# A change to a kernel

A Trainium2 kernel in raw Bass. Each change is traced through the code before it is run; then its result is given, and at the end why.

## The inputs

From the reference program:

~~~python
kernel_name = 'mk_decoder_postln_d1_seqx_r8_9e42a9'
~~~

The reference program's inputs, by name, type and shape:

~~~text
x: float32 [8, 128, 512]
ctx_4096: float32 [8, 128, 512]
L0_attn_scales_q: float32 [4, 4096]
L0_attn_scales_k: float32 [4, 1024]
L0_attn_scales_v: float32 [4, 1024]
L0_attn_scales_o: float32 [32, 512]
L0_attn_qw_q: int32 [512, 4096]
L0_attn_qw_k: int32 [512, 1024]
L0_attn_qw_v: int32 [512, 1024]
L0_attn_qw_o: int32 [4096, 512]
L0_xattn_Wq: float32 [512, 512]
L0_xattn_bq: float32 [512]
L0_xattn_Wk: float32 [512, 512]
L0_xattn_bk: float32 [512]
L0_xattn_Wv: float32 [512, 512]
L0_xattn_bv: float32 [512]
L0_ffn_weight: float32 [512, 512]
L0_ffn_lora_A: float32 [8, 512, 16]
L0_ffn_lora_B: float32 [8, 16, 512]
L0_ffn_gw1: float32 [32, 512]
L0_ffn_gb1: float32 [32]
L0_ffn_ln_gamma: float32 [32]
L0_ffn_ln_beta: float32 [32]
L0_ffn_gw2: float32 [8, 32]
L0_ffn_gb2: float32 [8]
~~~

## The kernel

This version passes the check below. Parts that the changes do not touch are left out, as marked.

~~~python
from contextlib import ExitStack
import numpy as np
import concourse.bass as bass
from concourse import mybir
F32 = mybir.dt.float32
F32R = mybir.dt.float32r
BF16 = mybir.dt.bfloat16
I32 = mybir.dt.int32
U32 = mybir.dt.uint32
ALU = mybir.AluOpType
ACT = mybir.ActivationFunctionType
AX = mybir.AxisListType
P = 128
NB = 8
T = NB * P
D = 512
KC = D // P
NKV = 8
QPK = 4
NT = 2 + QPK
HALF = T // 2
BPH = NB // 2
# ... lines 23 to 25 left out
XH = 16
XD = D // XH
XSCALE = 1.0 / float(np.sqrt(XD))
E = 8
R = 16
ER = E * R
GH = 4 * E
CAPACITY = float(int(3.0 * T / E))
# ... lines 34 to 41 stand in the diff
ARENA = 32768
HEADS_AT = 20480
OUTS = QPK * KC
RING = 3
LAST = 2 * NKV - 1
PRODUCTS = (
# ... lines 48 to 51 left out
TURNS = "V T0 T1 T2 T3".split()
def wait(eng, sem, value):
    if isinstance(value, int) and value <= 0:
        return
    eng.wait_ge(sem, value)
def build(nc, t, out):
    with ExitStack() as ctx:
        def sb(name, shape, dt=F32):
            return ctx.enter_context(nc.sbuf_tensor(name, shape, dt))
        def sem(name):
            return ctx.enter_context(nc.semaphore(name))
# ... lines 63 to 65 left out
        late = sb("late", [P, 2 * KC * T])
        with ExitStack() as first:
            w_sb = first.enter_context(nc.sbuf_tensor("w_sb", [P, NT, KC, P], F32R))
        w_area = sb("w_area", [P, NT * KC * P])
# ... lines 70 to 77 left out
        with ExitStack() as first:
            first.enter_context(nc.sbuf_tensor("before_heads", [P, HEADS_AT], F32))
# ... lines 80 to 82 left out
        at = [0]
        def carve(*shape, base=None):
            n = int(np.prod(shape))
            if base is not None:
                at[0] = base
            a = at[0]
            at[0] += n
            assert at[0] <= ARENA, at[0]
            v = arena[:, a:a + n]
            if len(shape) == 2:
                return v.rearrange("p (a b) -> p a b", b=shape[1])
            if len(shape) == 3:
                return v.rearrange("p (a b c) -> p a b c", b=shape[1], c=shape[2])
            return v
        w_int = carve(NT * KC * P).bitcast(I32).rearrange("p (c g n) -> p c g n", c=NT, g=KC)
        wo_int = carve(QPK * D).bitcast(I32).rearrange("p (h n) -> p h n", h=QPK)
        q_t = carve(QPK, T)
        k_t = carve(T)
        v_sb = carve(NB, P)
        raw = carve(RING, HALF)
        turned = carve(2, HALF)
        raw_cos = carve(2, HALF)
        probs = carve(2, QPK, P)
        probs_t = carve(2, QPK, P)
# ... lines 107 to 113 stand in the diff
            return out_scales[:, bass.ds(OUTS * j + u, 1)]
        def y_of(half, nt):
            return y[:, half * BPH:(half + 1) * BPH, nt * P:(nt + 1) * P]
# ... lines 117 to 126 left out
        raw_first = carve(NT, HALF, base=HEADS_AT)
        turned_first = carve(len(ROPE_TILES), HALF)
        cos_first = carve(len(ROPE_TILES), HALF)
        neg_max = small[:, 0:8].rearrange("p (s h) -> p s h", s=2)
        row_sum = small[:, 16:24].rearrange("p (s h) -> p s h", s=2)
        row_inv = small[:, 24:32].rearrange("p (s h) -> p s h", s=2)
# ... lines 133 to 146 stand in the diff
        x_s = [late[:, 7936:8064], late[:, 8064:8192]]
        x_r = [small[:, 128:256], small[:, 256:384]]
        x_c = small[:, 384:512]
        x3_t = carve(KC, T, base=16384)
        late_at = [3072]
        def carve_late(*shape):
            n = int(np.prod(shape))
            v = late[:, late_at[0]:late_at[0] + n]
# ... lines 155 to 195 left out
        ps = ctx.enter_context(nc.psum_tensor("ps", [P, 8, 512], F32))
        banks = [ps[:, i, :] for i in range(8)]
        product_ps = [banks[0], banks[1], banks[2], banks[7]]
# ... lines 199 to 244 left out
        y_turned = sem("y_turned")
        y_ready = sem("y_ready")
        stored = sem("stored")
        k2_in = sem("k2_in")
        q2_in = sem("q2_in")
        ctx_in = sem("ctx_in")
# ... lines 251 to 258 left out
        normed = sem("normed")
        x_turned = sem("x_turned")
        x_t_ready = sem("x_t_ready")
        proj2_done = sem("proj2_done")
        proj2_copied = sem("proj2_copied")
        scored2 = sem("scored2")
        scores2_copied = sem("scores2_copied")
# ... lines 266 to 299 left out
        def out_by_act(u):
            return u % KC == KC - 1
        def dve_index(u):
            return DVE_TILES * (u // KC) + u % KC
        def wait_out_read(eng, p, u):
            if out_by_act(u):
                wait(eng, out_scaled, KC * p + u // KC + 1)
            else:
                wait(eng, out_added, DVE_TILES * QPK * p + dve_index(u) + 1)
# ... lines 309 to 316 left out
        def product_bank(name):
            return product_ps[PRODUCTS.index(name) % 4]
        def first_bank(u):
            return first_ps[(KC * place(0, u // KC) + u % KC) % len(first_ps)]
        def group_bank(p, u):
            if p == 0:
                return banks[first_bank(u)]
            return product_bank(f"G{u}")
        def raw_of(p, c):
            return raw_first[:, c, :] if p == 0 else raw[:, c % RING, :]
        def wait_group_read(eng, p, u):
            if u % KC == 0:
                wait(eng, act_scaled, NT * p + place(p, u // KC) + 1)
# ... lines 330 to 335 stand in the diff
            while body >= -1:
                if at < 0:
                    at, body = at + len(TURNS), body - 1
                if TURNS[at] == "V" and -1 <= body < LAST:
                    wait(nc.tensor, v_ready, body + 2)
                    return
                if TURNS[at] != "V" and body >= 0:
                    wait(nc.tensor, probs_t_ready, BPH * body + int(TURNS[at][1:]) + 1)
                    return
                at -= 1
        def wait_product_bank(f, name):
            if f == -1:
                u = int(name[1:])
                before = KC * place(0, u // KC) + u % KC - len(first_ps)
                if before >= 0:
                    wait_group_read(nc.tensor, 0, KC * FIRST_TILES[before // KC] + before % KC)
                return
            at, body = PRODUCTS.index(name) - 4, f
            while body >= 0:
                if at < 0:
                    at, body = at + len(PRODUCTS), body - 1
                    continue
                kind, u = PRODUCTS[at][0], int(PRODUCTS[at][1:])
# ... lines 359 to 367 stand in the diff
                at -= 4
            bank = (0, 1, 2, 7)[PRODUCTS.index(name) % 4]
            places = [KC * c + g for c in FIRST_TILES for g in range(KC)]
            wait_group_read(nc.tensor, 0, [u for u in places if first_bank(u) == bank][-1])
        def att_bank(b):
            return banks[6 if b % 2 == 0 else 4]
# ... lines 374 to 388 stand in the diff
            if p == 0:
                return
            if c == RING + 1:
                wait(eng, v_turned, p + 1)
            elif c >= RING:
                wait(eng, cos_done, rope_index(p, c - RING) + 1)
                wait(eng, sin_done, rope_index(p, c - RING) + 1)
            elif p > 1:
# ... lines 397 to 399 left out
        def _(sp):
            def load_x(half, g):
                sp.dma_start(x_stage[:, g, half * HALF:(half + 1) * HALF],
                             t["x_t"][:, g, half * HALF:(half + 1) * HALF]).then_inc(x_in[half][g], 16)
            def load_first_w(c):
                sp.dma_start(w_int[:, c], t["qkv"][0][:, c]).then_inc(w_first_in[c], 16)
# ... lines 406 to 409 left out
            sp.dma_start(scales[:, :], t["qkv_scales"]).then_inc(scales_in, 16)
            load_first_w(2)
            load_first_w(3)
            sp.dma_start(consts[:, :, :], t["consts"]).then_inc(consts_in, 16)
# ... lines 414 to 425 left out
            def turn(p, c):
                wait(sp, dve_scaled, summed_count(p, c))
                i = rope_index(p, c)
                if i > 1:
                    wait(sp, rotated, RT + i - 1)
                for a, b in ((0, 64), (64, 0)):
                    sp.dma_start(turned[a:a + 64, i % 2, :], raw[b:b + 64, c % RING, :]).then_inc(turned_in[i % 2], 16)
            def turn_first(c):
                wait(sp, dve_scaled, summed_count(0, c))
                i = ROPE_TILES.index(c)
                for a, b in ((0, 64), (64, 0)):
                    sp.dma_start(turned_first[a:a + 64, i, :], raw_first[b:b + 64, c, :]).then_inc(first_turned_in[i], 16)
# ... lines 438 to 448 left out
            sp.dma_start(out_scales[:, :], t["o_scales"]).then_inc(out_scales_in, 16)
            sp.dma_start(bias_qk[:, :], t["bias_qk"]).then_inc(params_in, 16)
            sp.dma_start(gw2_t[:, :], t["gw2_t"]).then_inc(params_in, 16)
            sp.dma_start(params[:, :], t["params"].partition_broadcast(P)).then_inc(params_in, 16)
            W_PIECES = [(0, 1), (2,), (3,), (4,), (5,)]
            def first_phase(j):
                for k, c in enumerate(ROPE_TILES):
# ... lines 456 to 469 stand in the diff
            sp.wait_ge(w_ready, NT * NKV)
            sp.dma_start(wk2[:, :, :], t["wk2"]).then_inc(k2_in, 16)
            first_phase(NKV - 1)
            sp.wait_ge(wo_ready, QPK * NKV)
            sp.dma_start(wq2[:, :, :], t["wq2"]).then_inc(q2_in, 16)
            sp.wait_ge(group_done, GROUPS * 2 * NKV)
            sp.dma_start(bias_v, t["bias_v"].partition_broadcast(P)).then_inc(params_in, 16)
            sp.wait_ge(out_done, OUTS * 2 * NKV)
            sp.dma_start(wv2[:, :, :], t["wv2"]).then_inc(v2_in, 16)
            sp.wait_ge(proj2_done, UNITS)
            sp.dma_start(w_main[:, :, :], t["w_main"]).then_inc(experts_in, 16)
            sp.dma_start(w_ga[:, :, :], t["w_ga"]).then_inc(experts_in, 16)
            sp.dma_start(w_b[:, :], t["w_b"]).then_inc(experts_in, 16)
            for b in range(NB):
                sp.wait_ge(normed, 2 * NB + b + 1)
                sp.dma_start(out[:, b, :], y[:, b, :]).then_inc(stored, 16)
            sp.wait_ge(stored, 16 * NB)
        @block.gpsimd
        def _(pool):
# ... lines 489 to 502 left out
            def rotate(p, c):
# ... lines 504 to 507 left out
                half = p % 2
                dst = (k_t if c == 0 else q_t[:, c - 2, :])[:, half * HALF:(half + 1) * HALF]
                nc.gpsimd.tensor_tensor(dst, raw_cos[:, i % 2, :], turned[:, i % 2, :], ALU.add).then_inc(rotated, 1)
            def add_part(p, u):
                k = KC * p + u // KC
                wait(pool, out_scaled, k + 1)
                wait(pool, part_added, k)
                dst = y_of(p % 2, u % KC)
                nc.gpsimd.tensor_tensor(dst, by_tile(out_part[:, k % 2, :]), dst, ALU.add).then_inc(part_added, 1)
            def phase(f):
                project = f < LAST
# ... lines 519 to 573 left out
            def first_total(c):
# ... lines 575 to 577 left out
                dst = (k_t if c == 0 else q_t[:, c - 2, :])[:, 0:HALF]
                nc.gpsimd.tensor_tensor(dst, cos_first[:, i, :], turned_first[:, i, :], ALU.add).then_inc(rotated, 1)
# ... lines 580 to 584 left out
            first_cos(3)
            first_total(2)
# ... lines 587 to 594 stand in the diff
            groups = 0
            def inverse_deviation(layer, first, count):
                nonlocal groups
                groups += 1
                pool.wait_ge(tile_stats, layer * NB + first + count)
                nc.gpsimd.tensor_scalar(var_eps[:, first:first + count], mean_var[:, first:first + count, 1], EPS, 1.0,
                                        ALU.add, ALU.mult).then_inc(eps_added, 1)
# ... lines 602 to 613 stand in the diff
                inverse_deviation(1, first, count)
            pool.wait_ge(gate_var, 1)
# ... lines 616 to 619 left out
        def _(act):
            def cut_x(half, g):
                act.wait_ge(x_in[half][g], 16)
                nc.scalar.activation(x_hi[:, g, half * HALF:(half + 1) * HALF],
                                     x_stage[:, g, half * HALF:(half + 1) * HALF], ACT.Copy).then_inc(x_hi_ready, 1)
# ... lines 625 to 637 left out
            def exps(n):
                s = n % 2
                wait(act, max_done, n + 1)
                wait(act, probs_turned, n - 1)
                for h in range(QPK):
                    last = nc.scalar.activation(probs[:, s, h, :], score_ps[s][:, h * P:(h + 1) * P], ACT.Exp,
                                                bias=neg_max[:, s, h:h + 1],
                                                accum_out=row_sum[:, s, h:h + 1])
                last.then_inc(exp_done, 1)
            def seed_mask(n):
                s = n % 2
                wait(act, exp_done, n - 1)
                nc.scalar.activation(score_ps[s].rearrange("p (h k) -> p h k", k=P),
                                     mask.unsqueeze(1).broadcast_to([P, QPK, P]), ACT.Copy).then_inc(mask_seeded, 1)
            def normalise(n):
                s = n % 2
                wait(act, inv_ready, n + 1)
                for h in range(QPK):
                    last = nc.scalar.activation(probs[:, s, h, :], probs[:, s, h, :], ACT.Copy, scale=row_inv[:, s, h:h + 1])
                last.then_inc(probs_ready, 1)
            def copy_probs(n):
                s = n % 2
                wait(act, probs_turned, n + 1)
                wait(act, pv_done, n - 1)
                nc.scalar.activation(probs_t[:, s, :, :].rearrange("p h q -> p (h q)"), turn_ps[:, :],
                                     ACT.Copy).then_inc(probs_t_ready, 1)
            def copy_heads(n):
                p, b = n // BPH, n % NB
                half, q = b // BPH, slice((b % BPH) * P, (b % BPH + 1) * P)
                wait(act, pv_done, n + 1)
                wait(act, out_done, OUTS * (p - 1))
                nc.scalar.activation(heads_hi[:, half, :, q], pv_ps.rearrange("p (h q) -> p h q", q=P),
                                     ACT.Copy).then_inc(heads_hi_ready, 1)
            def scale_out(p, u):
                k = KC * p + u // KC
                wait(act, out_done, OUTS * p + u + 1)
                wait(act, part_added, k - 1)
                nc.scalar.activation(out_part[:, k % 2, :], out_bank(p, u), ACT.Copy,
                                     scale=out_scale_of(p // 2, u)).then_inc(out_scaled, 1)
            def copy_v(p):
                half = p % 2
                wait(act, v_turned, p + 1)
                wait(act, pv_done, BPH * (p - 1))
                nc.scalar.activation(v_sb[:, half * BPH:(half + 1) * BPH, :].rearrange("p b d -> p (b d)"),
# ... lines 682 to 689 stand in the diff
                wait(act, out_done, OUTS * (2 * j - 1) + KC * (h + 1))
                nc.scalar.activation(wo_sb[:, h, :], wo_int[:, h, :], ACT.Copy, bias=-ZERO).then_inc(wo_ready, 1)
            def phase(f):
                n = BPH * f
# ... lines 694 to 701 stand in the diff
                def seed(s):
                    if f >= 0 and n + s < NB * NKV:
                        seed_mask(n + s)
                def norm(s):
                    if f >= 0:
                        normalise(n + s)
                def copy_turned(s):
                    if f >= 0:
                        copy_probs(n + s)
# ... lines 711 to 757 left out
            def copy_x_lo(g):
                act.wait_ge(x_cut, g + 1)
                nc.scalar.activation(x_lo[:, g, HALF:], x_cut_bank(g), ACT.Copy).then_inc(x_lo_ready, 1)
# ... lines 761 to 784 left out
            phase(0)
            act.wait_ge(out_scales_in, 16)
# ... lines 787 to 808 stand in the diff
                nc.scalar.activation(xs[:, SLOT[b], :], xs[:, SLOT[b], :], ACT.Exp, scale=XSCALE).then_inc(exp2_done, 1)
            def seed_bias(b):
                i = 4 * KC + b
                wait(act, proj2_copied, i - 2)
# ... lines 813 to 850 stand in the diff
            seed_bias(3)
            act.wait_ge(apart2_ready, 1)
            nc.scalar.activation(x_c, x_c, ACT.Exp, scale=XSCALE).then_inc(factor2_ready, 1)
            exps2(4)
            copy_v2(1)
            seed_bias(4)
            exps2(5)
            exps2(6)
# ... lines 859 to 889 left out
        def _(dve):
# ... lines 891 to 908 left out
            def maxima(n):
                s = n % 2
                wait(dve, scored, n + 1)
                nc.vector.tensor_reduce(neg_max[:, s, :], score_ps[s][:, :].rearrange("p (h k) -> p h k", k=P),
                                        AX.X, ALU.max, negate=True).then_inc(max_done, 1)
            def inverse(n):
                s = n % 2
                wait(dve, exp_done, n + 1)
                nc.vector.reciprocal(row_inv[:, s, :], row_sum[:, s, :]).then_inc(inv_ready, 1)
            def cut_heads(n):
                b = n % NB
                half, q = b // BPH, slice((b % BPH) * P, (b % BPH + 1) * P)
                wait(dve, heads_hi_ready, n + 1)
                nc.vector.tensor_tensor(heads_lo[:, half, :, q], pv_ps.rearrange("p (h q) -> p h q", q=P),
                                        heads_hi[:, half, :, q].bitcast(F32), ALU.subtract).then_inc(heads_ready, 1)
            def add_out(p, u):
                i = DVE_TILES * QPK * p + dve_index(u)
                wait(dve, out_done, OUTS * p + u + 1)
                wait(dve, out_added, i + 1 - DVE_TILES)
                dst = y_of(p % 2, u % KC)
                nc.vector.scalar_tensor_tensor(dst, by_tile(out_bank(p, u)), out_scale_of(p // 2, u), dst,
                                               ALU.mult, ALU.add).then_inc(out_added, 1)
            def phase(f):
# ... lines 932 to 1009 left out
            first_sin(5)
            first_total(5)
# ... lines 1012 to 1018 stand in the diff
                for b in range(first, first + count):
                    if after is not None:
# ... lines 1021 to 1023 left out
                for b in range(first, first + count):
                    dve.wait_ge(stats_done, layer * NB + b + 1)
                    nc.vector.bn_aggr(mean_var[:, b, :], stats[:, b, :]).then_inc(tile_stats, 1)
            def layernorm_apply(layer, first, count):
                nonlocal rstds
                rstds += 1
                dve.wait_ge(rstd_ready, rstds)
                dve.wait_ge(tile_stats, layer * NB + first + count)
# ... lines 1032 to 1049 stand in the diff
            soft_steps = 0
            def step(ins):
                nonlocal soft_steps
                soft_steps += 1
                ins.then_inc(soft_step, 1)
                dve.wait_ge(soft_step, soft_steps)
# ... lines 1056 to 1058 left out
                return v.rearrange("p (g q) -> p g q", q=P)
            def fold(v, op, dst):
                for n in (1024, 512, 256):
# ... lines 1062 to 1075 stand in the diff
                first = BPH * h
                for b in range(first + 1, first + BPH):
                    dve.wait_ge(exp2_done, b + 1)
                    step(nc.vector.tensor_tensor(x_sum, xs[:, SLOT[b], :], xs[:, SLOT[first], :] if b == first + 1 else x_sum,
                                                 ALU.add))
                fold(x_sum, ALU.add, x_s[h])
            maximum2(0)
            shift(0)
# ... lines 1084 to 1086 left out
            nc.vector.tensor_tensor(x_c, x_m[0], x_m[1], ALU.subtract).then_inc(apart2_ready, 1)
# ... lines 1088 to 1097 left out
            def add_attended(b):
                dve.wait_ge(att_turned, b + 1)
                nc.vector.tensor_tensor(y[:, b, :].rearrange("p (d h) -> p d h", h=XH),
                                        banks[7].rearrange("p (h d) -> p d h", h=XH),
                                        y[:, b, :].rearrange("p (d h) -> p d h", h=XH), ALU.add).then_inc(attended2, 1)
# ... lines 1103 to 1134 left out
            for k in range(3):
                products, tiles, count = first_products(k)
                dve.wait_ge(hidden_done, tiles.stop)
                ins = nc.vector.tensor_tensor(hid[:, tiles, :], products[:, :, 0:GH],
# ... lines 1139 to 1163 left out
            for k in range(2):
                ins = nc.vector.tensor_tensor(onehot[:, :, k * E:(k + 1) * E], tiles_of(numbers, E),
# ... lines 1166 to 1174 left out
            for k in range(2):
                ins = nc.vector.tensor_tensor(gated[:, :, k * E:(k + 1) * E], onehot[:, :, k * E:(k + 1) * E],
# ... lines 1177 to 1182 left out
            for k in range(3):
                products, tiles, count = first_products(k)
# ... lines 1185 to 1207 left out
        def _(pe):
            def project(p, c, g):
                if p % 2 == 0 and g == 0:
                    wait(pe, w_ready, NT * (p // 2) + place(p, c) + 1)
                if p < 2 and c == 0:
                    wait(pe, x_hi_ready, KC * p + g + 1)
                    wait(pe, x_lo_ready, KC * p + g + 1)
                u, half = KC * c + g, p % 2
                wait_product_bank(p - 1, f"G{u}")
                for k, part in enumerate((x_hi, x_lo)):
                    mm = nc.tensor.matmul(group_bank(p, u), w_sb[:, c, g, :],
                                          part[:, g, half * HALF:(half + 1) * HALF],
                                          start=(k == 0), stop=(k == 1))
                mm.then_inc(group_done, 1)
            def scores(n):
                b, s = n % NB, n % 2
                wait(pe, mask_seeded, n - 1)
                if n % BPH == 0:
                    wait(pe, rotated, RT * (n // BPH + 1))
                if n < 2:
                    nc.tensor.matmul(score_ps[s][:, :], ident_b[:, :], mask_b[:, :, :].rearrange("p h k -> p (h k)"),
                                     start=True, stop=False)
                for h in range(QPK):
                    mm = nc.tensor.matmul(score_ps[s][:, h * P:(h + 1) * P], q_t[:, h, b * P:(b + 1) * P],
                                          k_t[:, b * P:(b + 1) * P], start=False, stop=(n >= 2 or h == QPK - 1),
                                          skip_group_check=(n >= 2))
                mm.then_inc(scored, 1)
            def turn_probs(n):
                s, p = n % 2, n // BPH
                wait(pe, probs_ready, n + 1)
                wait_turn_bank(p, f"T{n % BPH}")
                for h in range(QPK):
                    mm = nc.tensor.transpose(turn_ps[:, h * P:(h + 1) * P], probs[:, s, h, :], ident)
                mm.then_inc(probs_turned, 1)
            def turn_v(p):
# ... lines 1243 to 1246 left out
                for i in range(BPH):
                    mm = nc.tensor.transpose(turn_ps[:, i * P:(i + 1) * P], raw_of(p, 1)[:, i * P:(i + 1) * P], ident)
                mm.then_inc(v_turned, 1)
            def weigh_v(n):
                s, b = n % 2, n % NB
                wait(pe, probs_t_ready, n + 1)
                wait(pe, heads_ready, n)
                if n % BPH == 0:
                    wait(pe, v_ready, n // BPH + 1)
                nc.tensor.matmul(pv_ps[:, :], v_sb[:, b, :], probs_t[:, s, :, :].rearrange("p h q -> p (h q)"),
                                 start=True, stop=True).then_inc(pv_done, 1)
            def project_out(p, u):
                h, nt, half = u // KC, u % KC, p % 2
                if u == 0:
# ... lines 1261 to 1286 stand in the diff
                            project_out(f - 1, u)
                def score(s):
                    if f >= 0:
                        scores(n + s)
                def turn_values():
                    if f < LAST:
                        turn_v(f + 1)
                def turn(s):
                    if f >= 0:
                        turn_probs(n + s)
# ... lines 1297 to 1354 left out
            project(0, 0, 3)
            for c in FIRST_TILES[1:]:
                for g in range(KC):
                    project(0, c, g)
# ... lines 1359 to 1361 left out
                cut_x(g)
            turn_v(0)
# ... lines 1364 to 1378 stand in the diff
                mm.then_inc(x_turned, 1)
            def turn_y(b):
# ... lines 1381 to 1387 stand in the diff
            def next_unit(i, w, src):
                wait(pe, proj2_copied, i - 2)
# ... lines 1390 to 1401 stand in the diff
                first = b < 3
                if first:
                    wait(pe, proj2_copied, i - 2)
                    nc.tensor.matmul(proj2_bank(i), ones[0:1, :], bias_v[0:1, :], start=True, stop=False)
                else:
                    wait(pe, bias_seeded, b - 2)
                for g in range(KC):
                    mm = nc.tensor.matmul(proj2_bank(i), ctx_t[:, g, b * P:(b + 1) * P], wv2[:, g, :],
                                          start=False, stop=not first or g == KC - 1, skip_group_check=not first)
                mm.then_inc(proj2_done, 1)
# ... lines 1412 to 1445 stand in the diff
            pe.wait_ge(proj2_copied, 4 * KC)
            for b in range(BPH):
                scores2(BPH + b)
            pe.wait_ge(scores2_copied, NB - 1)
            for b in range(NB):
                values(b)
            def attend(b):
                pe.wait_ge(weights2_ready, b + 1)
                pe.wait_ge(proj2_copied, 4 * KC + b + 1)
                wait(pe, att_copied, b - 1)
                for n in range(KC):
                    for i in range(4):
                        h = 4 * n + i
                        mm = nc.tensor.matmul(att_bank(b)[32 * i:32 * i + 32, n * P:(n + 1) * P], v2[:, b, h * XD:(h + 1) * XD],
                                              xs[:, SLOT[b], (KC * i + n) * P:(KC * i + n + 1) * P], start=True, stop=True)
                mm.then_inc(pv2_done, 1)
            def turn_att(b):
                pe.wait_ge(att_copied, b + 1)
                wait(pe, attended2, b)
                for n in range(KC):
                    mm = nc.tensor.transpose(banks[7][:, n * P:(n + 1) * P], att_t[:, b % 2, n * P:(n + 1) * P], ident)
                mm.then_inc(att_turned, 1)
            def gate_and_lora(b):
                wait(pe, x_t_ready, NB + b + 1)
                for g in range(KC):
                    mm = nc.tensor.matmul(banks[b // 3][:, (b % 3) * (GH + ER):(b % 3 + 1) * (GH + ER)],
                                          x3_t[:, g, b * P:(b + 1) * P], w_ga[:, g, :], start=(g == 0), stop=(g == KC - 1))
                mm.then_inc(hidden_done, 1)
            def main(b, with_lora=False):
                wait(pe, x_t_ready, NB + b + 1)
                wait(pe, main_added, b - 1)
                for g in range(KC):
                    mm = nc.tensor.matmul(banks[3 + b % 2], x3_t[:, g, b * P:(b + 1) * P], w_main[:, g, :],
# ... lines 1479 to 1522 left out
            for b in range(NB):
                mm = nc.tensor.transpose(banks[6 + b // 4][0:GH, (b % 4) * P:(b % 4 + 1) * P], hid[:, b, :], ident)
            mm.then_inc(hid_turned, 1)
            main(2)
            for b in range(NB):
                if b % 4 == 0:
                    pe.wait_ge(hid_t_ready, b // 4 + 1)
                mm = nc.tensor.matmul(banks[5][:, b * E:(b + 1) * E], hid_t[0:GH, b * P:(b + 1) * P], gw2_t[:, :],
# ... lines 1531 to 1534 left out
            for b in range(NB):
                mm = nc.tensor.matmul(banks[5][:, 64:64 + 2 * E], ones[:, :], onehot[:, b, :], start=(b == 0), stop=(b == NB - 1))
# ... lines 1537 to 1540 left out
            for b in range(NB):
                mm = nc.tensor.transpose(banks[6 + b // 4][:, (b % 4) * P:(b % 4 + 1) * P], tmp[:, b, :], ident)
# ... lines 1543 to 1577 left out
    tokens = i["x"].reshape(T, D)
# ... lines 1579 to 1610 left out
~~~

## The check

Each version is built for the chip and then run in the instruction-level simulator with its race detector on. The run must end, and the outputs must be finite and agree with the reference within bounds. A version can fail by a data race, a semaphore race, a deadlock, NaN or inf, wrong values, a read of memory that it has not written, or a refusal by the build. The simulator fills memory that was never written with NaN and refuses most reads of bytes that still belong to an earlier tile.

## Change 1, to the kernel above

~~~diff
--- before.py
+++ after.py
@@ -34,8 +34,8 @@
 ALPHA = 1.0 / R
 EPS = 1e-5
 LN_GROUPS = [[(0, 2), (2, 2), (4, 2), (6, 2)], [(0, 2), (2, 2), (4, 2), (6, 2)], [(0, 2), (2, 2), (4, 2), (6, 1), (7, 1)]]
-K2_TILES = (1, 2, 3, 4)
 UNITS = 24
+UNIT_ORDER = list(range(UNITS))
 SLOT = [4, 5, 6, 7, 0, 1, 2, 3]
 APART = 5
 ROPE_TILES = [0, 2, 3, 4, 5]
@@ -107,7 +107,8 @@
         out_part = carve(2, HALF)
         scales = carve(NKV * NT * KC)
         out_scales = carve(NKV * OUTS)
-        assert at[0] <= HEADS_AT, at[0]
+        assert at[0] <= HEADS_AT - KC * HALF, at[0]
+        k2_halves = [carve(KC, HALF, base=HEADS_AT - KC * HALF), late[:, 3072:3072 + KC * HALF].rearrange("p (a b) -> p a b", b=HALF)]
         def scale_of(j, c, g):
             return scales[:, bass.ds((NT * KC) * j + (KC * c + g), 1)]
         def out_scale_of(j, u):
@@ -133,14 +134,13 @@
         xs = carve(NB, XH * P, base=0)
         wk2 = carve(KC, D, base=0)
         wq2 = carve(KC, D)
-        x2_t = carve(KC, T)
-        q2_t = carve(KC, T, base=16384)
+        x2_halves = [late[:, 5120:5120 + KC * HALF].rearrange("p (a b) -> p a b", b=HALF), carve(KC, HALF)]
+        q2_halves = [w_area[:, 0:KC * HALF].rearrange("p (a b) -> p a b", b=HALF), carve(KC, HALF, base=16384)]
         v2 = carve(NB, D, base=20480)
         wv2 = carve(KC, D, base=24576)
         ctx_t = carve(KC, T, base=28672)
         x_max = late[:, 0:XH * P]
-        x_sum = w_area[:, 0:XH * P]
-        k2_t = late[:, 3072:3072 + KC * T].rearrange("p (a b) -> p a b", b=T)
+        x_sum = late[:, 5120:5120 + XH * P]
         att_t = late[:, XH * P:XH * P + 2 * D].rearrange("p (s n) -> p s n", s=2)
         bias_v = late[:, 3072 + KC * T:3072 + KC * T + D]
         x_m = [late[:, 7680:7808], late[:, 7808:7936]]
@@ -330,6 +330,10 @@
             else:
                 wait(eng, dve_scaled, scaled_count(p, u // KC, u % KC))
         def out_bank(p, u):
+            if p == LAST - 1:
+                return banks[u % 3]
+            if p == LAST:
+                return product_ps[u % 4]
             return product_bank(f"O{u}")
         def wait_turn_bank(f, name):
             at, body = TURNS.index(name) - 1, f
@@ -359,9 +363,6 @@
                 if kind == "G" and body < LAST:
                     wait_group_read(nc.tensor, body + 1, u)
                     return
-                if kind == "G" and body == LAST and u // KC in K2_TILES and u % KC == 0:
-                    wait(nc.tensor, proj2_copied, K2_TILES.index(u // KC) + 1)
-                    return
                 if kind == "O" and body >= 1:
                     wait_out_read(nc.tensor, body - 1, u)
                     return
@@ -374,15 +375,19 @@
         def x_cut_bank(g):
             return banks[6 if g % 2 == 0 else 5]
         def turn_y_bank(b):
-            return banks[3 + b % 2] if b < BPH else banks[3]
+            return banks[b % 3] if b < BPH else banks[5 + b % 2]
         def turn2_bank(layer, b):
             if layer == 1:
                 return banks[5]
-            return banks[5 + b % 2] if b < BPH else banks[3]
+            return banks[3 + b % 2] if b < BPH else banks[5 + b % 2]
         def proj2_bank(i):
-            if i < BPH:
-                return product_bank(f"G{KC * K2_TILES[i]}")
+            if i < KC:
+                return banks[7]
+            if i < 2 * KC:
+                return banks[(3, 4, 0, 1)[i - KC]]
             return banks[i % 3]
+        def scores2_banks(b):
+            return ps[:, 4 * (b % 2):4 * (b % 2) + 4, :]
         def rope_index(p, c):
             return RT * (p - 1) + ROPE_TILES.index(c)
         def wait_ring(eng, p, c):
@@ -456,14 +461,15 @@
                     turn(2 * j + 1, c)
                     if j == 0 and k < BPH:
                         sp.dma_start(y[:, 2 * k:2 * k + 2, :], t["x"][:, 2 * k:2 * k + 2, :]).then_inc(y_in, 16)
+                    if j in (1, 2) and k < KC:
+                        half = slice((j - 1) * HALF, j * HALF)
+                        sp.dma_start(ctx_t[:, k, half], t["ctx_t"][:, k, half]).then_inc(ctx_in, 16)
             def second_phase(j):
                 for k, c in enumerate(ROPE_TILES):
                     turn(2 * j + 2, c)
                     load_wo_piece(j + 1, k)
                     if j + 2 < NKV:
                         load_w_pieces(j + 2, W_PIECES[k])
-                    if j == 0 and k < KC:
-                        sp.dma_start(ctx_t[:, k, :], t["ctx_t"][:, k, :]).then_inc(ctx_in, 16)
             for j in range(NKV - 1):
                 first_phase(j)
                 second_phase(j)
@@ -587,8 +593,10 @@
             first_cos(4)
             phase(0)
             pool.wait_ge(y_in, 16 * BPH)
-            for f in range(1, 2 * NKV):
+            for f in range(1, LAST):
                 phase(f)
+            for u in (3, 7, 11, 15):
+                add_part(LAST - 1, u)
             nc.gpsimd.memset(minus_half[:, :], -0.5).then_inc(ones_ready, 1)
             nc.gpsimd.memset(ones[:, :], 1.0).then_inc(ones_ready, 1)
             pool.wait_ge(ones_ready, 2)
@@ -602,12 +610,10 @@
                 pool.wait_ge(eps_added, groups)
                 nc.gpsimd.tensor_tensor(rstd[:, first:first + count], var_eps[:, first:first + count],
                                         minus_half[:, 0:count], ALU.pow).then_inc(rstd_ready, 1)
-            add_part(LAST, 3)
             inverse_deviation(0, 0, 2)
-            add_part(LAST, 7)
             inverse_deviation(0, 2, 2)
-            add_part(LAST, 11)
-            add_part(LAST, 15)
+            for u in (3, 7, 11, 15):
+                add_part(LAST, u)
             inverse_deviation(0, 4, 2)
             inverse_deviation(0, 6, 2)
             for first, count in LN_GROUPS[1]:
@@ -682,8 +688,8 @@
                                      turn_ps[:, :], ACT.Copy).then_inc(v_ready, 1)
             def copy_k2(i):
                 n, half = i % KC, i // (2 * KC)
-                act.wait_ge(proj2_done, i + 1)
-                nc.scalar.activation(k2_t[:, n, half * HALF:(half + 1) * HALF], proj2_bank(i), ACT.Identity,
+                act.wait_ge(proj2_done, UNIT_ORDER.index(i) + 1)
+                nc.scalar.activation(k2_halves[half][:, n, :], proj2_bank(i), ACT.Identity,
                                      bias=bias_qk[:, 4 + n:5 + n]).then_inc(proj2_copied, 1)
             def convert_wo(j, h):
                 wait(act, wo_in, 16 * QPK * (j + 1))
@@ -694,8 +700,6 @@
                 def scale_groups(c):
                     if f < LAST:
                         scale_group(f + 1, c)
-                    elif c in K2_TILES:
-                        copy_k2(K2_TILES.index(c))
                 def exp(s):
                     if f >= 0:
                         exps(n + s)
@@ -787,22 +791,22 @@
             for f in range(1, LAST):
                 phase(f)
             act.wait_ge(params_in, 48)
-            phase(LAST)
             def copy_y(b):
                 act.wait_ge(y_turned, b + 1)
                 nc.scalar.activation(y[:, b, :], turn_y_bank(b), ACT.Copy).then_inc(y_ready, 1)
             def copy_x_t(layer, b, dst):
                 act.wait_ge(x_turned, layer * NB + b + 1)
-                nc.scalar.activation(dst[:, :, b * P:(b + 1) * P],
+                at = b if layer == 1 else b % BPH
+                nc.scalar.activation(dst[:, :, at * P:(at + 1) * P],
                                      turn2_bank(layer, b).rearrange("p (c q) -> p c q", c=KC), ACT.Copy).then_inc(x_t_ready, 1)
             def copy_q2(i):
                 n, half = i % KC, i // (2 * KC + KC)
-                act.wait_ge(proj2_done, i + 1)
-                nc.scalar.activation(q2_t[:, n, half * HALF:(half + 1) * HALF], proj2_bank(i), ACT.Identity,
+                act.wait_ge(proj2_done, UNIT_ORDER.index(i) + 1)
+                nc.scalar.activation(q2_halves[half][:, n, :], proj2_bank(i), ACT.Identity,
                                      bias=bias_qk[:, n:n + 1]).then_inc(proj2_copied, 1)
             def copy_scores2(b):
                 act.wait_ge(scored2, b + 1)
-                nc.scalar.activation(xs[:, SLOT[b], :], ps[:, 4 * (b % 2):4 * (b % 2) + 4, :].rearrange("p a n -> p (a n)"),
+                nc.scalar.activation(xs[:, SLOT[b], :], scores2_banks(b).rearrange("p a n -> p (a n)"),
                                      ACT.Copy).then_inc(scores2_copied, 1)
             def exps2(b):
                 act.wait_ge(shifted2, b + 1)
@@ -813,38 +817,69 @@
                 nc.scalar.activation(proj2_bank(i), bias_v, ACT.Copy).then_inc(bias_seeded, 1)
             def copy_v2(b):
                 i = 4 * KC + b
-                act.wait_ge(proj2_done, i + 1)
+                act.wait_ge(proj2_done, UNIT_ORDER.index(i) + 1)
                 nc.scalar.activation(v2[:, b, :], proj2_bank(i), ACT.Copy).then_inc(proj2_copied, 1)
+            n = BPH * LAST
+            exps(n)
+            seed_mask(n + 2)
+            scale_out(LAST - 1, 3)
+            copy_k2(0)
+            exps(n + 1)
+            seed_mask(n + 3)
+            normalise(n)
+            scale_out(LAST - 1, 7)
+            normalise(n + 1)
+            exps(n + 2)
+            copy_probs(n)
+            scale_out(LAST - 1, 11)
+            copy_k2(1)
+            copy_heads(n)
+            copy_probs(n + 1)
+            exps(n + 3)
+            scale_out(LAST - 1, 15)
+            copy_heads(n + 1)
+            normalise(n + 2)
+            normalise(n + 3)
             copy_y(0)
             copy_y(1)
-            scale_out(LAST, 3)
+            copy_k2(2)
+            copy_probs(n + 2)
             copy_y(2)
             copy_y(3)
+            copy_heads(n + 2)
+            copy_probs(n + 3)
+            copy_heads(n + 3)
+            copy_k2(3)
+            copy_x_t(0, 0, x2_halves[0])
+            copy_x_t(0, 1, x2_halves[0])
+            scale_out(LAST, 3)
+            copy_x_t(0, 2, x2_halves[0])
+            copy_x_t(0, 3, x2_halves[0])
             scale_out(LAST, 7)
             scale_out(LAST, 11)
-            copy_x_t(0, 0, x2_t)
-            copy_x_t(0, 1, x2_t)
             scale_out(LAST, 15)
-            copy_x_t(0, 2, x2_t)
-            copy_x_t(0, 3, x2_t)
+            copy_q2(4)
             wait(act, part_added, QPK * 2 * NKV)
-            for n in range(KC):
-                copy_y(BPH + n)
-                copy_q2(KC + n)
+            for b in range(BPH):
+                copy_y(BPH + b)
+            for i in range(5, 8):
+                copy_q2(i)
+            for b in range(BPH):
+                copy_x_t(0, BPH + b, x2_halves[1])
             for b in range(BPH):
                 copy_scores2(b)
             act.wait_ge(params_in, 64)
-            for b in range(BPH):
-                copy_x_t(0, BPH + b, x2_t)
-                copy_k2(2 * KC + b)
-                if b > 1:
-                    exps2(b - 2)
+            copy_k2(8)
+            copy_k2(9)
+            exps2(0)
+            copy_k2(10)
+            exps2(1)
+            copy_k2(11)
+            exps2(2)
             copy_q2(12)
-            exps2(2)
-            copy_q2(13)
             exps2(3)
-            copy_q2(14)
-            copy_q2(15)
+            for i in range(13, 16):
+                copy_q2(i)
             for b in range(BPH):
                 copy_scores2(BPH + b)
             copy_v2(0)
@@ -1012,7 +1047,7 @@
             phase(0)
             dve.wait_ge(y_in, 16 * BPH)
             dve.wait_ge(out_scales_in, 16)
-            for f in range(1, 2 * NKV):
+            for f in range(1, LAST):
                 phase(f)
             rstds = 0
             def layernorm_stats(layer, first, count, after=None, value=0):
@@ -1032,18 +1067,34 @@
                 for b in range(first, first + count):
                     nc.vector.tensor_scalar(y[:, b, :], y[:, b, :], mean_var[:, b, 0:1], rstd[:, b:b + 1],
                                             ALU.subtract, ALU.mult).then_inc(normed, 1)
-            add_out(LAST, 0)
-            add_out(LAST, 1)
+            def outs_before(*products):
+                for u in products:
+                    add_out(LAST - 1, u)
+            n = BPH * LAST
+            maxima(n)
+            maxima(n + 1)
+            outs_before(0, 1, 2)
+            inverse(n)
+            outs_before(4)
+            inverse(n + 1)
+            outs_before(5, 6, 8)
+            maxima(n + 2)
+            outs_before(9, 10)
+            cut_heads(n)
+            inverse(n + 2)
+            maxima(n + 3)
+            outs_before(12, 13, 14)
+            inverse(n + 3)
+            cut_heads(n + 1)
             layernorm_stats(0, 0, 2, y_ready)
-            add_out(LAST, 2)
-            add_out(LAST, 4)
+            cut_heads(n + 2)
             layernorm_apply(0, 0, 2)
             layernorm_stats(0, 2, 2, y_ready)
-            add_out(LAST, 5)
-            add_out(LAST, 6)
+            cut_heads(n + 3)
             layernorm_apply(0, 2, 2)
-            for u in (8, 9, 10, 12, 13, 14):
-                add_out(LAST, u)
+            for u in range(OUTS):
+                if not out_by_act(u):
+                    add_out(LAST, u)
             for first, count in LN_GROUPS[0][2:]:
                 layernorm_stats(0, first, count, y_ready)
                 layernorm_apply(0, first, count)
@@ -1062,14 +1113,16 @@
                     step(nc.vector.tensor_tensor(v[:, 0:n], v[:, 0:n], v[:, n:2 * n], op))
                 step(nc.vector.tensor_tensor(dst, v[:, 0:P], v[:, P:2 * P], op))
             def maximum2(h):
+                for b in range(BPH * h + 1, BPH * (h + 1)):
+                    maximum_with(h, b)
+                fold(x_max, ALU.max, x_m[h])
+            def maximum_with(h, b):
                 first = BPH * h
-                for b in range(first + 1, first + BPH):
-                    dve.wait_ge(scores2_copied, b + 1)
-                    step(nc.vector.tensor_tensor(x_max, xs[:, SLOT[b], :], xs[:, SLOT[first], :] if b == first + 1 else x_max,
-                                                 ALU.max))
-                fold(x_max, ALU.max, x_m[h])
-            def shift(h):
-                for b in range(BPH * h, BPH * (h + 1)):
+                dve.wait_ge(scores2_copied, b + 1)
+                step(nc.vector.tensor_tensor(x_max, xs[:, SLOT[b], :], xs[:, SLOT[first], :] if b == first + 1 else x_max,
+                                             ALU.max))
+            def shift(h, *tiles):
+                for b in tiles or range(BPH * h, BPH * (h + 1)):
                     nc.vector.tensor_tensor(by_group(xs[:, SLOT[b], :]), by_group(xs[:, SLOT[b], :]), over_groups(x_m[h]),
                                             ALU.subtract).then_inc(shifted2, 1)
             def add_exps(h):
@@ -1261,26 +1314,29 @@
                     wait(pe, heads_ready, BPH * (p + 1))
                 if nt == 0:
                     wait(pe, wo_ready, QPK * (p // 2) + h + 1)
-                wait_product_bank(p + 1, f"O{u}")
+                if p < LAST - 1:
+                    wait_product_bank(p + 1, f"O{u}")
+                elif p == LAST - 1 and u >= 3:
+                    wait_out_read(pe, p, u - 3)
+                elif p == LAST:
+                    wait(pe, proj2_copied, KC)
+                    if u >= 4:
+                        wait_out_read(pe, p, u - 4)
                 for k, part in enumerate((heads_hi, heads_lo)):
                     mm = nc.tensor.matmul(out_bank(p, u), wo_sb[:, h, nt * P:(nt + 1) * P], part[:, half, h, :],
                                           start=(k == 0), stop=(k == 1))
                 mm.then_inc(out_done, 1)
             def channels_by_token(i, w, src):
-                nt, half = i % KC, i // (2 * KC)
+                nt = i % KC
                 for g in range(KC):
-                    mm = nc.tensor.matmul(proj2_bank(i), w[:, g, nt * P:(nt + 1) * P], src[:, g, half * HALF:(half + 1) * HALF],
+                    mm = nc.tensor.matmul(proj2_bank(i), w[:, g, nt * P:(nt + 1) * P], src[:, g, :],
                                           start=(g == 0), stop=(g == KC - 1))
                 mm.then_inc(proj2_done, 1)
             def phase(f):
                 n = BPH * f
                 def groups(c, *which):
                     for g in which:
-                        if f < LAST:
-                            project(f + 1, c, g)
-                        elif g == 0 and c in K2_TILES:
-                            wait_product_bank(f, f"G{KC * c}")
-                            channels_by_token(K2_TILES.index(c), wk2, ctx_t)
+                        project(f + 1, c, g)
                 def outs(*products):
                     if f > 0:
                         for u in products:
@@ -1364,15 +1420,12 @@
             pe.wait_ge(mask_ready, 3)
             for f in range(LAST):
                 phase(f)
-            pe.wait_ge(k2_in, 16)
-            pe.wait_ge(ctx_in, 16 * KC)
-            phase(LAST)
             def turn_x(layer, b):
                 pe.wait_ge(normed, layer * NB + b + 1)
                 if layer == 1:
                     wait(pe, x_t_ready, NB + b)
-                else:
-                    wait(pe, x_t_ready, b - 1 if b < BPH else b)
+                elif b % BPH > 1:
+                    wait(pe, x_t_ready, b - 1)
                 bank = turn2_bank(layer, b)
                 for g in range(KC):
                     mm = nc.tensor.transpose(bank[:, g * P:(g + 1) * P], y[:, b, g * P:(g + 1) * P], ident)
@@ -1381,7 +1434,8 @@
                 last = LAST + b // BPH
                 pe.wait_ge(out_added, DVE_TILES * QPK * last)
                 pe.wait_ge(part_added, QPK * last)
-                wait(pe, y_ready, b - 1 if b < BPH else b)
+                if b == 3 or b > BPH + 1:
+                    wait(pe, y_ready, b - 2 if b == 3 else b - 1)
                 for nt in range(KC):
                     mm = nc.tensor.transpose(turn_y_bank(b)[:, nt * P:(nt + 1) * P], y[:, b, nt * P:(nt + 1) * P], ident)
                 mm.then_inc(y_turned, 1)
@@ -1390,12 +1444,12 @@
                 channels_by_token(i, w, src)
             def scores2(b):
                 wait(pe, scores2_copied, b - 1)
-                tokens = slice(b * P, (b + 1) * P)
+                half, tokens = b // BPH, slice((b % BPH) * P, (b % BPH + 1) * P)
                 for n in range(KC):
                     for i in range(4):
                         rows = slice(XD * i, XD * i + XD)
-                        mm = nc.tensor.matmul(banks[4 * (b % 2) + i][:, n * P:(n + 1) * P],
-                                              k2_t[rows, n, tokens], q2_t[rows, n, tokens], start=True, stop=True)
+                        mm = nc.tensor.matmul(scores2_banks(b)[:, i, n * P:(n + 1) * P], k2_halves[half][rows, n, tokens],
+                                              q2_halves[half][rows, n, tokens], start=True, stop=True)
                 mm.then_inc(scored2, 1)
             def values(b):
                 i = 4 * KC + b
@@ -1412,34 +1466,78 @@
             def outs_last(*products):
                 for u in products:
                     project_out(LAST, u)
+            def outs_before(*products):
+                for u in products:
+                    project_out(LAST - 1, u)
+            def keys(i, *chunks):
+                if 0 in chunks:
+                    wait(pe, proj2_copied, i)
+                for g in chunks:
+                    mm = nc.tensor.matmul(proj2_bank(i), wk2[:, g, i * P:(i + 1) * P], ctx_t[:, g, 0:HALF],
+                                          start=(g == 0), stop=(g == KC - 1))
+                if KC - 1 in chunks:
+                    mm.then_inc(proj2_done, 1)
+            n = BPH * LAST
+            pe.wait_ge(k2_in, 16)
+            pe.wait_ge(ctx_in, 16 * 2 * KC)
+            wait_out_read(pe, LAST - 2, OUTS - 1)
+            keys(0, 0, 1, 2, 3)
+            scores(n)
+            scores(n + 1)
+            outs_before(0, 1, 2, 3, 4, 5)
+            keys(1, 0, 1, 2)
+            turn_probs(n)
+            outs_before(6, 7)
+            scores(n + 2)
+            outs_before(8, 9)
+            keys(1, 3)
+            weigh_v(n)
+            turn_probs(n + 1)
+            outs_before(10, 11)
+            scores(n + 3)
+            keys(2, 0)
+            weigh_v(n + 1)
+            outs_before(12, 13, 14, 15)
+            keys(2, 1, 2, 3)
+            turn_probs(n + 2)
             turn_y(0)
             turn_y(1)
-            outs_last(0, 1, 2, 3)
             turn_y(2)
+            keys(3, 0)
+            weigh_v(n + 2)
             turn_y(3)
-            outs_last(4, 5, 6, 7, 8, 9, 10, 11)
+            turn_probs(n + 3)
+            keys(3, 1, 2)
+            weigh_v(n + 3)
+            keys(3, 3)
             turn_x(0, 0)
             turn_x(0, 1)
-            outs_last(12, 13, 14, 15)
+            outs_last(0, 1, 2, 3)
             turn_x(0, 2)
             turn_x(0, 3)
+            outs_last(*range(4, OUTS))
             pe.wait_ge(q2_in, 16)
             pe.wait_ge(x_t_ready, BPH)
+            channels_by_token(4, wq2, x2_halves[0])
             pe.wait_ge(out_added, DVE_TILES * QPK * 2 * NKV)
             pe.wait_ge(part_added, QPK * 2 * NKV)
-            for n in range(KC):
-                turn_y(BPH + n)
-                next_unit(KC + n, wq2, x2_t)
+            for b in range(BPH):
+                turn_y(BPH + b)
+            for i in range(5, 8):
+                channels_by_token(i, wq2, x2_halves[0])
+            for b in range(BPH):
+                turn_x(0, BPH + b)
+            pe.wait_ge(x_t_ready, NB)
             pe.wait_ge(proj2_copied, 2 * KC)
             for b in range(BPH):
                 scores2(b)
             pe.wait_ge(scores2_copied, BPH - 1)
-            for b in range(BPH):
-                turn_x(0, BPH + b)
-                next_unit(2 * KC + b, wk2, ctx_t)
-            pe.wait_ge(x_t_ready, NB)
-            for n in range(KC):
-                next_unit(3 * KC + n, wq2, x2_t)
+            for i in range(8, 12):
+                wait(pe, proj2_copied, i - 2)
+                channels_by_token(i, wk2, ctx_t[:, :, HALF:])
+            for i in range(12, 16):
+                wait(pe, proj2_copied, i - 2)
+                channels_by_token(i, wq2, x2_halves[1])
             pe.wait_ge(ones_ready, 2)
             pe.wait_ge(params_in, 64)
             pe.wait_ge(v2_in, 16)
~~~

### Trace

1. Inventory, in diff order.
- `K2_TILES` goes; `UNIT_ORDER` is the identity list.
- `k2_halves`, `x2_halves` and `q2_halves` replace whole tensors, and `x_sum` moves to `late`.
- `out_bank` gets special cases for p 14 and 15. `turn_y_bank`, `turn2_bank` and `proj2_bank` are remapped, and `scores2_banks` is new.
- SP: `ctx_t` arrives in eight half loads.
- Pool: `phase(15)` becomes four `add_part(14, u)`, and the last parts are regrouped.
- ACT: `phase(15)` is unrolled, with reordered copies.
- DVE: `phase(15)` is unrolled, `maximum2` is split, and `shift` takes tiles.
- PE: new waits in `project_out`, `turn_x` and `turn_y`; `keys` is new; the tail is reordered.

2. Do the new SBUF areas collide? Arena in words: `w_int` 0–3072, `wo_int` –5120, `q_t` –9216, `k_t` –10240, `v_sb` –11264, `raw` –12800, `turned` –13824, `raw_cos` –14848, `probs` –15872, `probs_t` –16896, `out_part` –17920, scales –18240. The assert limit is 18432, so it holds. `k2_halves[0]` is 18432–20480, free until `x3_t`. `q2_halves[1]` at 16384–18432 is written from unit 12 on, after every `scale_out`. `x2_halves[1]` at 4096–6144 follows `wq2`, which ends at 4096, and is written after the last scores. `xs` slot 2 covers it only at `copy_scores2(6)`, after unit 15. No clash here.

3. `late`: `k2_halves[1]` 3072–5120, `x2_halves[0]` 5120–7168, `bias_v` from 7168. `x_sum` at 5120 is written after `exp2_done`, later than units 4–7 read `x2_halves[0]`. `q2_halves[0]` in `w_area` is written after `proj2_done` 5, which follows every `project` on PE. The `carve_late` tensors are left out and cannot be placed against `x_sum`.

4. `ctx_in`: j 1 and 2, k 0..3, gives eight loads, 128; PE waits `16 * 2 * KC` = 128. This matches.

5. Does the unrolled last phase hang? n = 60.
- `scores(60)` needs `mask_seeded` 59; the `seed` condition shows the earlier phase seeding up to 61. ACT adds 62 and 63.
- PE O3 waits for the read of O0; DVE adds 0,1,2 after `maxima(61)`. `keys(1)` waits `proj2_copied` 1, given by `copy_k2(0)`.
- `turn_probs(60)` needs `probs_ready` 61, from `normalise(60)`, whose `inverse(60)` precedes `add_out(14,4)`.
- Middle: O8 waits O5; `exps(62)` needs `maxima(62)`, after DVE adds 5,6,8. PE issues `scores(62)`, O8 and O9 without needing ACT beyond O3. `keys(2,0)` waits for `copy_k2(1)`, which needs `keys(1,3)`, already issued.
- End: `weigh_v(63)` needs `heads_ready` 63, DVE `cut_heads(62)`, which sits after `layernorm_stats(0,0,2)`; that needs `copy_y(1)`, before `copy_k2(2)` on ACT. `layernorm_apply(0,0,2)` needs only the pool's first group. `cut_heads(63)` follows. The chain runs out without a cycle.

6. Banks in that phase. O(14,u) use 0,1,2 by u%3, each from u=3 gated by `wait_out_read(pe, p, u - 3)`. For u<3 the gate is `heads_ready` 60 at u=0; whether DVE's phase 14 adds O12–O14 before its last `cut_heads` is in omitted lines. `keys` uses bank 7 after `wait_out_read(pe, LAST - 2, OUTS - 1)`; `PRODUCTS` is omitted too. Both stay open.

7. `turn_y(0..3)` uses banks 0,1,2,0. The prior O13, O14, O15 are covered by `out_added` 180 and `part_added` 60; `turn_y(3)` waits `y_ready` 1, so `copy_y(0)` has left bank 0. O(15,0..3) wait `proj2_copied` 4, and `copy_k2(3)` follows `copy_y(3)` on the strict-FIFO ACT queue. That orders all four banks.

8. `turn_x(0,0..3)` uses banks 3,4,3,4; b=2 waits `x_t_ready` 1 and b=3 waits 2. Unit 4 in bank 3 comes after `x_t_ready` 4. Closed by `pe.wait_ge(x_t_ready, BPH)`.

9. Second half, `turn_y(4..7)`: `banks[5 + b % 2]` gives 5,6,5,7's bank 6. `if b == 3 or b > BPH + 1` gives b=6 `y_ready` 5 and b=7 `y_ready` 6. So after `turn_y(7)`, PE knows `copy_y(4)` and `copy_y(5)` are done. `copy_y(6)` (reads bank 5) and `copy_y(7)` (reads bank 6) may be pending.

10. Next on PE: units 5,6,7 in banks 4,0,1. `channels_by_token` has no wait. Then `turn_x(0,4)`, whose bank is `turn2_bank(0,4)` = `banks[5 + b % 2]` = bank 5. Its waits: `pe.wait_ge(normed, 5)`; for b=4 the branch `elif b % BPH > 1` is false, so nothing else. Does normed 5 imply `copy_y(6)`, that is `y_ready` 7?

11. `normed` 5 comes from `layernorm_apply(0,4,2)`, after `layernorm_stats(0,4,2,y_ready)`. The exact `after` wait is omitted, but it sits in a loop over b = 4,5, and tiles 4,5 need only `y_ready` 6. `rstd_ready` comes from `inverse_deviation(0,4,2)`, which waits `tile_stats` 6, likewise blind to tile 6. The group (6,2) is processed afterwards. So nothing printed orders ACT's `copy_y(6)` read of bank 5 before PE's transpose into bank 5.

12. Could some other edge supply it? ACT runs `copy_y(4..7)` and then `copy_q2(5..7)`; `proj2_copied` 8, which covers the latter, is waited after the `turn_x` calls. `copy_x_t` likewise is later on ACT. Same for `turn_x(0,5)`: bank 6, `normed` 6, against `copy_y(7)` and `y_ready` 8. For b=6, `x_t_ready` 5 would cover it, too late. The three units in between give delay, not order. The Trainium skill's PSUM page says a bank must be guarded by a semaphore and that a TensorE write against a ScalarE read on one bank and quadrant is a collision.

13. Remaining places. `scores2(0)` banks 0–3 and `scores2(1)` 4–7 follow `x_t_ready` 8 and `proj2_copied` 8. Units 8–15 in banks i%3 follow `scores2_copied` 3 and `proj2_copied` i-2. `scores2(4)` follows `proj2_copied` 16. These are ordered. Matmul operands keep their dtype source pattern and column width.

14. Weighing: the hang walk closes, and the SBUF plan fits. The first exposed fault is the pair in steps 10–12, a missing `y_ready` order on banks 5 and 6. It is absent on every schedule as an ordering, though time may separate the accesses. The forecast is a data race report; wrong values would be only a consequence. The residual doubt is the omitted `after` wait.

Verdict before the run: it fails with a data race (chance of passing: 13 in 100).

### Result

The version failed with a data race.

~~~text
PsumBankConflict: PSUM bank conflict (core 0): PE WRITE(ps) and the earlier Activation READ(ps) both use PSUM bank 5, partitions 0-31, and nothing orders them: the earlier instruction is Activation instruction #947 and engine PE is only synchronized with Activation instructions through #946.
Prior Instruction I-3534 : ACT Activation wait:S[y_turned]>=7 out=[dt.float32@y_set+3072:[[4096, 128], [1, 512]]] in=[dt.float32@ps_set+2560:[[4096, 128], [1, 512]], 0, 1, 0] func=ActivationFunctionType.Copy  update:S[y_ready]++1
Current Instruction I-9143 :  PE Matmult wait:S[normed]>=5 out=[dt.float32@ps_set+2560:[[4096, 128], [1, 128]]] in=[dt.float32@consts_set:[[768, 128], [1, 128]], dt.float32@y_set+2048:[[4096, 128], [1, 128]]] start_tensor_calc=True stop_tensor_calc=True is_transpose=True tile_size=(128, 128) tile_position=(0, 0) 
~~~

## Trying a fix

Steps 9 to 12 found it: Activation #947 is `copy_y(6)` reading bank 5 (`y_turned` 7), the PE write is `turn_x(0, 4)` behind `normed` 5. Bank 6 has the same gap with `copy_y(7)`. PE needs `y_ready` 8 before `turn_x(0, 4)`.

~~~diff
--- before.py
+++ after.py
@@ -1526,4 +1526,5 @@
             for i in range(5, 8):
                 channels_by_token(i, wq2, x2_halves[0])
+            pe.wait_ge(y_ready, NB)
             for b in range(BPH):
                 turn_x(0, BPH + b)
~~~

`y_ready` reaches 8 only after `copy_y(7)`, and ACT runs `copy_y(6)` before it, so both banks are released. All `turn_y` calls are already issued by then, and ACT reaches those copies without any later PE result, so no cycle arises. The remaining doubt is a fault later in the tail, chiefly `x_sum` at its new place in `late` beside the left-out `carve_late` tensors. A pass is more likely than not. Chance of passing: 77 in 100.

The patched version passed the check.

The run confirms the repair in the simulator; the patched version was not run on a chip. It cures both banks, because PE now has an order after `copy_y(6)` and `copy_y(7)`. It asks slightly more than needed: `turn_x(0, 4)` needs only `y_ready` 7, so its possible overlap with `copy_y(7)` is given up. The doubt about `x_sum` rested on left-out lines; the run reported no fault there.

## Why change 1 failed

In the passing kernel `turn_x(0, 4)` stood behind `pe.wait_ge(scores2_copied, BPH - 1)`. ACT issues those copies after every `copy_y`, so that wait also ordered `turn_x(0, 4)` after the `copy_y` reads.

The deciding rule is the PSUM page's: guard by bank and quadrant, because a TensorE write beside a ScalarE read is a hardware collision. A chip could return 1004 or wrong data when the two overlap (not run).

The trace in hindsight. The forecast was right, and steps 9 to 12 decided it.

Step 5, "the `seed` condition shows the earlier phase seeding up to 61", is not supported by what it cites: the condition only bounds `n + s < NB * NKV`, that is 64. The calls are left out. Its "without needing ACT beyond O3" is false for the in-order PE stream: `turn_probs(n)` comes before `scores(n + 2)` and waits for `normalise(n)`, which ACT issues after `scale_out(LAST - 1, 3)`. That adds no cycle, because `normalise(n)` needs nothing that PE issues after `turn_probs(n)`.

Step 9's "5,6,5,7's bank 6" is garbled; the banks are 5,6,5,6.

Step 11 rested on the left-out `after` wait. The message settles it: PE was synchronized only through #946. The second pair of step 12, on bank 6, is not named by the message, but the patched version orders it too. The doubts of steps 3 and 6 stay in left-out lines; the patched version's run reports no fault there in the simulator.

To carry over. When a reordering moves PSUM work ahead of a wait on another engine, or gives it other banks, check for each bank that the new write is ordered after the last read of that bank, by a wait of its own or by an earlier wait that implies it. A count that an earlier tile can reach does not give that order.
